# A change to a kernel

A Trainium2 kernel in raw Bass for eight cores. Each change is traced through the code before it is run; then its result is given, and at the end why.

## The inputs

From the reference program:

~~~python
kernel_name = 'mk_adaln_d1_jaxref_1024_5c5384'
~~~

The reference program's inputs, by name, type and shape, before any split over the cores:

~~~text
L0_attn_x: float32 [8, 4096, 1024]
L0_attn_W_qkv: float32 [1024, 3072]
L0_attn_b_qkv: float32 [3072]
L0_attn_ln_w: float32 [1024]
L0_attn_ln_b: float32 [1024]
L0_ffn_router_w: float32 [1024, 4]
L0_ffn_router_b: float32 [4]
L0_ffn_load_balancer: float32 [4]
L0_ffn_sw_w1: float32 [1024, 4096]
L0_ffn_sw_w3: float32 [1024, 4096]
L0_ffn_sw_w2: float32 [4096, 1024]
L0_ffn_me_eq_w: float32 [1024, 1024]
L0_ffn_me_eq_b: float32 [1024]
L0_ffn_me_wv: float32 [1024, 1024]
L0_ffn_me_bv: float32 [1024]
L0_ffn_me_wo: float32 [1024, 1024]
L0_ffn_me_bo: float32 [1024]
L0_ffn_me_c1w: float32 [1024, 2048]
L0_ffn_me_c1b: float32 [2048]
L0_ffn_me_c2w: float32 [2048, 1024]
L0_ffn_me_c2b: float32 [1024]
L0_ffn_ce_syn_w: float32 [1024, 1024]
L0_ffn_ce_syn_b: float32 [1024]
L0_ffn_ce_wv: float32 [1024, 1024]
L0_ffn_ce_bv: float32 [1024]
L0_ffn_ce_wo: float32 [1024, 1024]
L0_ffn_ce_bo: float32 [1024]
L0_ffn_ce_n1g: float32 [1024]
L0_ffn_ce_n1b: float32 [1024]
L0_ffn_ce_f1w: float32 [1024, 2048]
L0_ffn_ce_f1b: float32 [2048]
L0_ffn_ce_f2w: float32 [2048, 1024]
L0_ffn_ce_f2b: float32 [1024]
L0_ffn_ce_n2g: float32 [1024]
L0_ffn_ce_n2b: float32 [1024]
L0_ffn_ce_gen_w: float32 [1024, 1024]
L0_ffn_ce_gen_b: float32 [1024]
L0_ffn_ml_w1: float32 [1024, 4096]
L0_ffn_ml_b1: float32 [4096]
L0_ffn_ml_w2: float32 [4096, 1024]
L0_ffn_ml_b2: float32 [1024]
L0_c: float32 [8, 1024]
L0_wmod: float32 [1024, 6144]
~~~

## The kernel

This version passes the check below. Parts that the changes do not touch are left out, as marked.

~~~python
import contextlib
import itertools
import numpy as np
import ml_dtypes
import concourse.bass as bass
import concourse.mybir as mybir
from concourse.bass_utils import run_bass_kernel_spmd
F32 = mybir.dt.float32
BF16 = mybir.dt.bfloat16
AF = mybir.ActivationFunctionType
ALU = mybir.AluOpType
B, T, D = 8, 4096, 1024
# ... lines 13 to 25 left out
V_MLB1 = 23
# ... lines 27 to 33 stand in the diff
        self.value = {}
        self.counting = True
    def sig(self, sem, key=None, by=1):
        self.now[sem] = self.now.get(sem, 0) + by
        if key is not None:
            self.value[sem, key] = self.now[sem]
        return by
    def at(self, sem, key):
        return self.value.get((sem, key), 1) if self.counting else self.value[sem, key]
    def rewind(self):
        self.now = {}
# ... lines 45 to 57 left out
def build_nc():
# ... lines 59 to 65 left out
    for nm, n in SLOTS.items():
        dt_in(nm, [n, 128, SLOT])
    for nm in WHOLE:
# ... lines 69 to 85 left out
    def sbt(name, shape, dtype=F32):
        return es.enter_context(nc.sbuf_tensor(name, shape, dtype))
    with es:
# ... lines 89 to 95 left out
        hA = sbt("hA", [128, 8, 512], BF16)
        sT = sbt("sT", [128, 1536], BF16)
        xb = sbt("xb", [128, 4, 512], BF16)
        sq = sbt("sq", [128, 4, 512], BF16)
        var = sbt("var", [128, 2, 512])
# ... lines 101 to 104 left out
        stmp = sbt("stmp", [128, 4, 512], BF16)
# ... lines 106 to 110 left out
        sums = sbt("sums", [128, 128], BF16)
# ... lines 112 to 132 left out
        P = [es.enter_context(nc.psum_tensor(f"p{i}", [128, 512], F32)) for i in range(8)]
# ... lines 134 to 138 left out
        S = {n: es.enter_context(nc.semaphore(n)) for n in names}
        C = Counts()
        acc = accs[:, :].rearrange("p (fc t) -> p fc t", t=1024)
        hbuf = hbufs[:, :].rearrange("p (fc t) -> p fc t", t=1024)
        u = us[:, :].rearrange("p (k t) -> p k t", t=1024)
        xh = xzs[:, :].rearrange("p (fc t) -> p fc t", t=512)
# ... lines 145 to 152 left out
        kT, synL, mwo = matrix(acc16[:, 0:8192]), matrix(acc16[:, 8192:16384]), matrix(acc16[:, 8192:16384])
        cwv, e1t = matrix(us[:, 0:8192]), matrix(us[:, 0:8192])
        f1t, e2t = matrix(us[:, 8192:16384]), matrix(us[:, 8192:16384])
        mwv = matrix(hbufs[:, :])
        whole = {"kT": kT, "cwv": cwv, "synL": synL, "mwv": mwv, "mwo": mwo}
        image = {"m0": images(hbufs[:, :], 4), "m2": images(acc16[:, 0:8192], 4),
                 "m1": images(acc16[:, 0:16384], 8)}
        ckc, b2c, t1c, t1m, t2m, bqk = [bcol[:, i, :] for i in range(6)]
        c0c = bcol[:, 6, 0:1]
# ... lines 162 to 168 stand in the diff
            o = (ringpos.get(key, 0) % NSLOT) * SLOT
# ... lines 170 to 188 left out
        def tensor(t):
            turn = {"F": 0, "A": 0}
            frees = {}
            def claim(i, key):
                bank_of[key] = i
                if i in frees:
                    sem, k = frees[i]
                    t.wait_ge(S[sem], C.at(sem, k))
                return P[i]
# ... lines 198 to 221 left out
            def group(p, lhs, rhs, key, n=8, cols=slice(0, 512)):
# ... lines 223 to 252 stand in the diff
                                if i % 2 == 0:
                                    w = weights((hh, "m0", i // 2), 256)
# ... lines 255 to 265 left out
                            group(take("A", key, "dve"),
                                  lambda k: hA[:, k, tt * 128:(tt + 1) * 128],
                                  lambda k: held[k // 4][:, k % 4, :], key)
# ... lines 269 to 275 stand in the diff
                            for tt in range(4):
                                for k in range(8):
                                    m = t.matmul(p[:, tt:tt + 1],
# ... lines 279 to 286 stand in the diff
                            key = (hh, "s", j)
                            t.wait_ge(S["act"], C.at("act", (hh, "k", 7)))
                            group(take("A", key, "dve"),
# ... lines 290 to 297 stand in the diff
                            p = take("A", key, "act")
                            js = [j for j in (2, 5, 3, 4, 1, 0) if j in key_tiles(hh)]
                            for j in js:
                                lo, hi = span_of(j)
                                n = (hi - lo + 1) * 128
                                m = t.matmul(p[:, lo * 128:(hi + 1) * 128],
                                             vring[:, ring6(hh, j - 2), dc * 128:(dc + 1) * 128],
# ... lines 305 to 324 stand in the diff
                    if mc % 2 == 0:
# ... lines 326 to 332 left out
            def product(nm, lhs, rhs_of, blocks, work, steps, extra=None, by_parts=False):
                count = 0
                ringed = isinstance(rhs_of, str)
                for j in blocks:
                    if by_parts:
                        part_weight("kT", 0)
                    if ringed:
                        rhs = [weights((0, rhs_of, 2 * j + kh), 512) for kh in range(2)]
                    for m in range(8):
                        if by_parts and m % 2 == 0 and m:
                            part_weight("kT", m // 2)
                        key = (nm, j, m)
                        p = take("F", key, "act")
                        for k in range(8):
                            r = rhs[k // 4][:, k % 4, :] if ringed else rhs_of[:, k, half(j)]
                            mt = t.matmul(p[:], lhs[:, k, m * 128:(m + 1) * 128], r, start=k == 0,
                                          stop=k == 7 and extra is None)
                        if extra is not None:
                            for c in range(4):
                                mt = t.matmul(p[:, c * 128:(c + 1) * 128],
                                              extra[:, j * 4 + c, m * 128:(m + 1) * 128],
                                              identb[:], start=False, stop=c == 3)
                        mt.then_inc(S["mm"], C.sig("mm", key))
                        if count < steps:
                            next(work)
                            if (nm, 8 * j + m) in TWICE:
                                next(work)
                            count += 1
                    if ringed and rhs_of in COLUMN_OF:
                        nm_of, src = COLUMN_OF[rhs_of]
                        column((nm_of, j),
                               lambda m: [rhs[k // 4][:, k % 4, m * 128:(m + 1) * 128]
                                          for k in range(8)], src, 4)
                    if ringed:
                        release((0, rhs_of, 2 * j))
                        release((0, rhs_of, 2 * j + 1))
# ... lines 369 to 397 left out
            def run(work, steps):
                for s in range(steps):
# ... lines 400 to 406 stand in the diff
            part_weight("synL", 1)
            product("f1t", cwv, synL, range(1, 2), a, 1)
            t.wait_ge(S["act"], C.at("act", "silc"))
            modulation(0, 16)
            column("wkb", of_whole(kT), "bq", 8)
            column("t1c", of_whole(cwv), "bs", 8)
            key_constant()
            bias_rows()
            t.wait_ge(S["act"], C.at("act", ("f1t", 1, 7)))
            product("m2", f1t, "cwo", range(1), a, 6, synL)
# ... lines 417 to 423 stand in the diff
            product("e1t", mwv, "eqT", range(1, 2), a, 8)
            modulation(32, 40)
            column("t1m", of_whole(mwv), "be", 8)
# ... lines 427 to 437 stand in the diff
                if q + 1 < NQ:
# ... lines 439 to 505 left out
                def project(nm, nchunks, rhs, evac, first, between):
                    for c in range(nchunks):
                        if c % 2 == 0:
                            w = weights((q, nm, first + c // 2), 256)
                        off = (c % 2) * 128
                        for n in range(2):
                            key = (q, nm, first // 8, c, n)
                            group(take("F", key, evac), lambda k: w[:, k, off:off + 128],
                                  lambda k: rhs[:, k, half(n)], key)
# ... lines 515 to 546 stand in the diff
                project("f1", 16, z, "act", 0, nothing)
                for fc in range(8):
                    w = weights((q, "f2", fc), 128)
                    for n in range(2):
                        key = (q, "f2", 0, fc, n)
                        p = take("F", key, "dve")
                        for k in range(16):
# ... lines 554 to 556 left out
                            m = t.matmul(p[:], w[:, k, :], u[:, k, half(n)], start=k == 0,
# ... lines 558 to 565 stand in the diff
                out_stage("ml2", 0, ("act", "ml1"))
                project("ml1", 16, hbuf, "act", 8, nothing)
# ... lines 568 to 570 left out
        def scalar(s):
            def sig(key):
                return C.sig("act", key)
            def rstd_of(key, n):
                s.wait_ge(S["dve"], C.at("dve", key + ("var",)))
                s.activation(var[:, n, :], var[:, n, :], AF.Ln, bias=epsc[:, 0:1]).then_inc(
                    S["act"], sig(key + ("ln",)))
                s.wait_ge(S["act"], C.at("act", key + ("ln",)))
                s.activation(rstd[:, n, :], var[:, n, :], AF.Exp, scale=-0.5).then_inc(
                    S["act"], sig(key + ("rstd",)))
            def attention(hh):
                for st in range(STEPS):
# ... lines 583 to 613 stand in the diff
                                             P[bank_of[hh, "k", i]][
                                                 :, first * 128:(first + cnt) * 128].rearrange(
# ... lines 616 to 655 stand in the diff
                                         bias=modc[:, 24 + fc:25 + fc],
# ... lines 657 to 659 left out
            def product(nm, blocks, work, steps, image_of=None):
                count = 0
                for j in blocks:
                    for m in range(8):
                        key = (nm, j, m)
                        s.wait_ge(S["mm"], C.at("mm", key))
                        p = P[bank_of[key]][:]
                        if image_of is None:
                            out = image[nm][:, 2 * j:2 * j + 2, m, :]
                            p = p.rearrange("p (i n) -> p i n", n=256)
                        else:
                            out = image_of[:, m, half(j)]
                        s.activation(out, p, AF.Copy).then_inc(S["act"], sig(key))
                        if count < steps:
                            next(work)
                            if (nm, 8 * j + m) in TWICE:
                                next(work)
                            count += 1
            def store_images(nm, n, flat):
                s.wait_ge(S["act"], C.at("act", (nm, n // 2 - 1, 7)))
                s.dma_start(out=fused_sc[nm].rearrange("i p n -> p i n"),
                            in_=flat.rearrange("p (i n) -> p i n", i=n)).then_inc(S[nm + "st"], 16)
            def run(work, steps):
                for st in range(steps):
                    next(work)
# ... lines 685 to 689 left out
            s.wait_ge(S["const"], C.at("const", "all"))
# ... lines 691 to 697 stand in the diff
            product("m2", range(1), a, 6)
            product("m2", range(1, 2), a, 8)
            store_images("m2", 4, acc16[:, 0:8192])
# ... lines 701 to 713 stand in the diff
                S["act"], sig(("gate", 1)))
            def ffn(q):
# ... lines 716 to 718 left out
                def router(k):
# ... lines 720 to 723 left out
                    if 14 <= k <= 21:
# ... lines 725 to 729 left out
                        s.activation(grow[:, e, half(n)], P[bank_of[key]][:], AF.Copy).then_inc(
                            S["act"], sig(key))
                def evac(key, out, func, bias):
                    s.wait_ge(S["mm"], C.at("mm", key))
                    s.activation(out, P[bank_of[key]][:], func, bias=bias).then_inc(
                        S["act"], sig(key))
# ... lines 736 to 742 stand in the diff
                                         AF.Copy).then_inc(S["act"], sig((q, nm, n, "mb")))
                        if c == 3:
                            rstd_of((q, nm, n), n)
                for part in range(2):
                    for c in range(16):
                        for n in range(2):
# ... lines 749 to 754 left out
                            s.activation(stmp[:, i % 4, :], P[bank_of[key]][:], AF.Silu).then_inc(
# ... lines 756 to 793 left out
        def vector(v):
            def done(key):
                v.wait_ge(S["dve"], C.at("dve", key))
            def sig(key):
                return C.sig("dve", key)
            def attention(hh):
                def normalise(nm, pair, out):
                    if pair == 0:
                        v.wait_ge(S["act"], C.at("act", (hh, nm, "rstd")))
                    for fc in (2 * pair, 2 * pair + 1):
                        if fc >= 4:
                            v.wait_ge(S["act"], C.at("act", (hh, out, fc - 4)))
                        v.tensor_tensor(xb[:, fc % 4, :], xh[:, fc, :], P[6][:],
                                        ALU.subtract).then_inc(S["dve"], sig((hh, nm, "sub", fc)))
                    for fc in (2 * pair, 2 * pair + 1):
                        done((hh, nm, "sub", fc))
                        v.tensor_mul(xb[:, fc % 4, :], xb[:, fc % 4, :], rstd[:, 0, :]).then_inc(
                            S["dve"], sig((hh, nm, "mul", fc)))
                def variance(nm, after):
# ... lines 813 to 818 stand in the diff
                        if s == 0 and hh:
# ... lines 820 to 845 stand in the diff
                            n, o = (hi - lo + 1) * 128, (lo - (j - 2)) * 128
                            v.wait_ge(S["mm"], C.at("mm", (hh, "s", j)))
                            slot = ring6(hh, j - 2)
                            v.scalar_tensor_tensor(sT[:, S_AT[j]:S_AT[j] + n],
                                                   P[bank_of[hh, "s", j]][:, 0:n],
# ... lines 851 to 867 stand in the diff
                        if fc >= 3:
                            done((hh, "x1", fc - 3))
                        v.tensor_tensor(tmp, hA[:, fc, :], meanb[:, 0, :], ALU.subtract).then_inc(
# ... lines 871 to 875 left out
                        done((hh, "x1 mul", fc))
                        v.scalar_tensor_tensor(xh[:, fc, :], tmp,
# ... lines 878 to 887 stand in the diff
                v.tensor_copy(hl[:, :, 0], src).then_inc(S["dve"], sig(("high", nm)))
                done(("high", nm))
                v.tensor_tensor(hl[:, :, 1], src, hl[:, :, 0], ALU.subtract).then_inc(
                    S["dve"], sig(("hl", nm)))
            def column(key, out, first, nout):
# ... lines 893 to 896 left out
                else:
                    v.tensor_tensor(out, ps[:, 0:2 * nout:2], first, ALU.add).then_inc(
# ... lines 899 to 919 left out
            def run(work, steps):
                for s in range(steps):
                    next(work)
            v.memset(epsc[:], EPS).then_inc(S["dve"], sig("eps"))
            v.wait_ge(S["const"], C.at("const", "all"))
            v.tensor_scalar(sums[:], ones[:], RINV, None, ALU.mult).then_inc(S["dve"], sig("sums"))
            high_low("bk", vecs[:, V_BK, :])
# ... lines 927 to 933 stand in the diff
# ... lines 934 to 936 left out
            done("bqk")
            high_low("bqk", bqk)
            high_low("bs", vecs[:, V_SYNB, :])
            high_low("be", vecs[:, V_EQB, :])
            run(a, 1)
            modulation(0, 16)
            v.tensor_scalar_add(dcols[:, DC_CAPL:DC_CAPL + 8], modc[:, 8:16], 1.0).then_inc(
                S["dve"], sig("ca"))
            column("wkb", bcol[:, 7, :], None, 8)
            done("wkb")
# ... lines 947 to 951 left out
            v.tensor_copy(c0c, P[bank_of["c0"]][:, 0:1]).then_inc(S["dve"], sig("c0"))
            v.wait_ge(S["mm"], C.at("mm", "rb"))
            v.tensor_copy(rbl[:], P[bank_of["rb"]][:, 0:4]).then_inc(S["dve"], sig("rb"))
            for h in range(2):
                v.wait_ge(S["mm"], C.at("mm", ("bv", h)))
                v.tensor_copy(bvrows[:, half(h)], P[bank_of["bv", h]][:]).then_inc(
# ... lines 958 to 963 left out
            v.tensor_tensor(b2c, b2c, vecs[:, V_SYNB, :], ALU.add).then_inc(S["dve"], sig("b2 all"))
# ... lines 965 to 968 left out
# ... lines 969 to 975 stand in the diff
# ... lines 976 to 978 left out
            done("cb")
            column("t1m", t1m, vecs[:, V_MEBV, :], 8)
# ... lines 981 to 995 stand in the diff
# ... lines 996 to 1000 left out
                def add_waiting():
                    key, g, fc, n = waiting.pop()
                    done(key)
                    v.scalar_tensor_tensor(acc[:, fc, half(n)], gtmp[:, g, :],
                                           dcols[:, DC_GB + fc:DC_GB + fc + 1], acc[:, fc, half(n)],
                                           ALU.mult, ALU.add).then_inc(
# ... lines 1007 to 1045 left out
                def two(out, a, b, op, key):
# ... lines 1047 to 1097 left out
                            v.tensor_tensor(var[:, n, :], P[bank_of[q, nm, n, "meansq"]][:],
                                            var[:, n, :], ALU.subtract).then_inc(
                                S["dve"], sig((q, nm, n, "var")))
# ... lines 1101 to 1121 left out
                for part in range(2):
                    for c in range(16):
                        for n in range(2):
# ... lines 1125 to 1128 left out
                            v.tensor_mul(u[:, c, half(n)], stmp[:, i % 4, :],
                                         P[bank_of[q, "u3", part, c, n]][:]).then_inc(
# ... lines 1131 to 1134 left out
                            next(work, None)
# ... lines 1136 to 1148 stand in the diff
                        if fc >= 2:
                            done((q, "n1", "pair", fc // 2 - 1, n))
                        v.tensor_mul(sq[:, 2 * n + fc % 2, :], z[:, fc, half(n)],
                                     z[:, fc, half(n)]).then_inc(
                            S["dve"], sig((q, "n1", "sq", fc, n)))
# ... lines 1154 to 1160 stand in the diff
                for fc in range(8):
                    for n in range(2):
                        key = (q, "f2", 0, fc, n)
                        v.wait_ge(S["mm"], C.at("mm", key))
                        v.scalar_tensor_tensor(z[:, fc, half(n)], P[bank_of[key]][:],
                                               vecs[:, V_F2B, fc:fc + 1], z[:, fc, half(n)],
                                               ALU.add, ALU.add).then_inc(S["dve"], sig(key))
# ... lines 1168 to 1174 stand in the diff
                    for n in range(2):
# ... lines 1176 to 1285 left out
def _host_inputs(inputs):
# ... lines 1287 to 1309 left out
    shared = dict(
        wmod=_columns(inputs["L0_wmod"], 8, 256),
        qT=_columns(wqkv[:, 0:1024].T, 4, 512), kT=_columns(wqkv[:, 1024:2048].T, 8, 256),
        wv=_columns(wqkv[:, 2048:3072], 4, 512),
        cwv=whole(f["ce_wv"]),
        synL=_columns(f["ce_syn_w"].T, 8, 512), cwo=_columns(f["ce_wo"], 4, 512),
# ... lines 1316 to 1342 left out
~~~

## The check

Each version is built for the chip and then run in the instruction-level simulator with its race detector on. The run must end, and the outputs must be finite and agree with the reference within bounds. A version can fail by a data race, a semaphore race, a deadlock, NaN or inf, wrong values, a read of memory that it has not written, or a refusal by the build. The simulator fills memory that was never written with NaN and refuses most reads of bytes that still belong to an earlier tile.

## Change 1, to the kernel above

~~~diff
--- before.py
+++ after.py
@@ -27,7 +27,9 @@
 DC_CAPL, DC_CBPL, DC_GA, DC_GB, DC_GW, DC_GB2 = 0, 8, 16, 24, 32, 40
 NSLOT = 8
 SLOT = 2048
-STEPS = 48
+STEPS = 42
+TREE = [0, 1, 1, 2, 1, 2, 2, 3]
+FOLD = {1: [(0, 1)], 3: [(1, 2), (0, 1)], 5: [(1, 2)], 7: [(2, 3), (1, 2), (0, 1)]}
 class Counts:
     def __init__(self):
         self.now = {}
@@ -162,7 +164,8 @@
         BHL = {"bk": 0, "bq": 1, "bqk": 2, "bs": 3, "t1c": 4, "be": 5, "t1m": 6, "t2m": 7}
         def half(n):
             return slice(n * 512, (n + 1) * 512)
-        TWICE = {("m1", i) for i in (18, 19, 28, 29, 30, 31)}
+        PROJ = [0, 3, 6, 9, 12, 14, 16]
+        TWICE = {("m1", i) for i in (17, 28, 30, 31)}
         loads, ringpos = [], {}
         bank_of = {}
         def wview(key, n):
@@ -223,30 +226,24 @@
                 for k in range(n):
                     m = t.matmul(p[:, cols], lhs(k), rhs(k), start=k == 0, stop=k == n - 1)
                 m.then_inc(S["mm"], C.sig("mm", key))
-            def stat(key, i, n, mean_rhs, sq_rhs, bm, bq):
-                if i == 0:
-                    claim(bm, key + ("mean",))
-                    claim(bq, key + ("meansq",))
-                if mean_rhs is not None:
-                    t.matmul(P[bm][:], sums[:], mean_rhs[0], start=i == 0, stop=mean_rhs[1])
-                t.matmul(P[bq][:], sums[:], sq_rhs, start=i == 0, stop=i == n - 1).then_inc(
-                    S["mm"], C.sig("mm", key + ("stat", i)))
+            def stat(key, bm, bq, mean, square):
+                claim(bm, key + ("mean",))
+                claim(bq, key + ("meansq",))
+                t.matmul(P[bm][:], sums[:], mean, start=True, stop=True)
+                t.matmul(P[bq][:], sums[:], square, start=True, stop=True).then_inc(
+                    S["mm"], C.sig("mm", key + ("stat",)))
+            def half_stat(hh, nm):
+                t.wait_ge(S["dve"], C.at("dve", (hh, nm, "folded")))
+                stat((hh, nm), 6, 7, xb[:, 0, :], sq[:, 0, :])
+                frees[6] = ("act", (hh, nm, "mb")) if nm == "lna" else ("dve", (hh, nm, "sub", 7))
+                frees[7] = ("dve", (hh, nm, "var"))
             def attention(hh):
                 held = {}
                 for s in range(STEPS):
-                    if 1 <= s <= 4:
-                        for fc in (2 * s - 2, 2 * s - 1):
-                            t.wait_ge(S["act"], C.at("act", (hh, "ln1", "sq", fc)))
-                            pair = None
-                            if fc % 2 == 0:
-                                t.wait_ge(S["dve"], C.at("dve", (hh, "ln1", "xb", fc // 2)))
-                                pair = xb[:, fc // 2, :], fc == 6
-                            stat((hh, "ln1"), fc, 8, pair, sq[:, fc % 4, :], 6, 7)
-                        if s == 4:
-                            frees[6] = ("dve", (hh, "ln1", "sub", 7))
-                            frees[7] = ("dve", (hh, "ln1", "var"))
-                    if 13 <= s <= 16:
-                        for i in range(4 * (s - 13), 4 * (s - 13) + 4):
+                    if s == 4:
+                        half_stat(hh, "ln1")
+                    if 10 <= s <= 15:
+                        for i in range(PROJ[s - 10], PROJ[s - 9]):
                             if i == 0:
                                 t.wait_ge(S["act"], C.at("act", (hh, "h1", 7)))
                             if i < 8:
@@ -269,7 +266,7 @@
                             if tt == 3:
                                 release((hh, "wv", 2 * dv))
                                 release((hh, "wv", 2 * dv + 1))
-                        if s == 16:
+                        if s == 15:
                             key = (hh, "keyb")
                             t.wait_ge(S["dve"], C.at("dve", "wkb16"))
                             p = take("A", key, "dve")
@@ -279,8 +276,8 @@
                                                  hA[:, k, tt * 128:(tt + 1) * 128],
                                                  wkb[:, k:k + 1], start=k == 0, stop=k == 7)
                             m.then_inc(S["mm"], C.sig("mm", key))
-                    if 17 <= s <= 19:
-                        for j in (2 * s - 34, 2 * s - 33):
+                    if 16 <= s <= 18:
+                        for j in (2 * s - 32, 2 * s - 31):
                             if j not in key_tiles(hh):
                                 continue
                             lo, hi = span_of(j)
@@ -290,8 +287,8 @@
                                   lambda k: kring[:, ring6(hh, j - 2), k, :],
                                   lambda k: hA[:, k, lo * 128:(hi + 1) * 128], key,
                                   cols=slice(0, (hi - lo + 1) * 128))
-                    if 20 <= s <= 23:
-                        for dc in (2 * s - 40, 2 * s - 39):
+                    if 19 <= s <= 22:
+                        for dc in (2 * s - 38, 2 * s - 37):
                             if dc == 0:
                                 t.wait_ge(S["dve"], C.at("dve", (hh, "s", 5)))
                             key = (hh, "o", dc)
@@ -305,20 +302,10 @@
                                              sT[:, S_AT[j]:S_AT[j] + n],
                                              start=j == js[0], stop=j == js[-1])
                             m.then_inc(S["mm"], C.sig("mm", key))
-                    if 22 <= s <= 25:
-                        for fc in (2 * s - 44, 2 * s - 43):
-                            t.wait_ge(S["dve"], C.at("dve", (hh, "lna", "sq", fc)))
-                            stat((hh, "lna"), fc, 8, (hA[:, fc, :], fc == 7), sq[:, fc % 4, :], 6, 7)
-                        if s == 25:
-                            frees[6] = ("act", (hh, "lna", "mb"))
-                            frees[7] = ("dve", (hh, "lna", "var"))
-                    if 31 <= s <= 38:
-                        fc = s - 31
-                        t.wait_ge(S["act"], C.at("act", (hh, "ln2", "sq", fc)))
-                        stat((hh, "ln2"), fc, 8, (xb[:, fc % 4, :], fc == 7), sq[:, fc % 4, :], 6, 7)
-                        if fc == 7:
-                            frees[6] = ("dve", (hh, "ln2", "sub", 7))
-                            frees[7] = ("dve", (hh, "ln2", "var"))
+                    if s == 24:
+                        half_stat(hh, "lna")
+                    if s == 35:
+                        half_stat(hh, "ln2")
                     yield
             def modulation(first, last):
                 for mc in range(first, last):
@@ -400,7 +387,7 @@
                     next(work)
             a = itertools.chain(attention(0), attention(1))
             product("m0", kT, "qT", range(1), a, 0, None, True)
-            product("m0", kT, "qT", range(1, 2), a, 8)
+            product("m0", kT, "qT", range(1, 2), a, 5)
             whole_weight("cwv")
             part_weight("synL", 0)
             product("f1t", cwv, synL, range(1), a, 0)
@@ -417,7 +404,7 @@
             ahead("mwv")
             product("m2", f1t, "cwo", range(1, 2), a, 8, synL)
             modulation(16, 24)
-            run(a, 4)
+            run(a, 1)
             whole_weight("mwv")
             product("e1t", mwv, "eqT", range(1), a, 8)
             modulation(24, 32)
@@ -427,11 +414,10 @@
             whole_weight("mwo")
             t.wait_ge(S["act"], C.at("act", ("e1t", 1, 7)))
             product("e2t", mwo, e1t, range(1), a, 5)
-            product("e2t", mwo, e1t, range(1, 2), a, 8)
+            product("e2t", mwo, e1t, range(1, 2), a, 6)
             column("t2m", of_whole(mwo), "t1m", 8)
             t.wait_ge(S["act"], C.at("act", ("e2t", 1, 7)))
             product("m1", e2t, "c1", range(4), a, 32)
-            run(a, 2)
             modulation(40, 48)
             def ffn(q):
                 work = iter(())
@@ -515,32 +501,26 @@
                         if c % 2 == 1:
                             release((q, nm, first + c // 2))
                         between(c)
-                def norm_stat(nm, p):
+                def norm_stat(nm):
                     for n in range(2):
-                        t.wait_ge(S["dve"], C.at("dve", (q, nm, "pair", p, n)))
+                        t.wait_ge(S["dve"], C.at("dve", (q, nm, "folded", n)))
                         bm, bq = (6, 7) if n == 0 else (4, 5)
-                        stat((q, nm, n), p, 4, (xb[:, n, :], p == 3), xb[:, 2 + n, :], bm, bq)
-                        if p == 3:
-                            frees[bm] = ("act", (q, nm, n, "mb"))
-                            frees[bq] = ("dve", (q, nm, n, "var"))
+                        stat((q, nm, n), bm, bq, xb[:, n, :], xb[:, 2 + n, :])
+                        frees[bm] = ("act", (q, nm, n, "mb"))
+                        frees[bq] = ("dve", (q, nm, n, "var"))
                 for part in range(2):
                     e0_hidden(part)
                     out_stage("w2", part, ("dve", "u"))
                 for left in work:
                     pass
-                def stats_behind(nm):
-                    def between(c):
-                        if c in (2, 4, 6):
-                            norm_stat(nm, c // 2 - 1)
-                    return between
                 def last_stat(nm):
                     def between(c):
                         if c == 0:
-                            norm_stat(nm, 3)
+                            norm_stat(nm)
                     return between
                 def nothing(c):
                     return None
-                project("m2", 8, hbuf, "act", 0, stats_behind("n1"))
+                project("m2", 8, hbuf, "act", 0, nothing)
                 project("m1", 16, hbuf, "act", 0, last_stat("n1"))
                 out_stage("c2", 0, ("act", "m1"))
                 t.wait_ge(S["dve"], C.at("dve", (q, "n1", "out", 7, 1)))
@@ -558,8 +538,6 @@
                                          stop=k == 15)
                         m.then_inc(S["mm"], C.sig("mm", key))
                     release((q, "f2", fc))
-                    if fc in (2, 4, 6):
-                        norm_stat("n2", fc // 2 - 1)
                 project("ml1", 16, hbuf, "act", 0, last_stat("n2"))
                 t.wait_ge(S["dve"], C.at("dve", (q, "n2", "out", 7, 1)))
                 project("gen", 8, z, "dve", 0, nothing)
@@ -583,31 +561,31 @@
                     if st <= 3:
                         s.wait_ge(S[f"xload{st}"], 16 * (hh + 1))
                         for fc in (2 * st, 2 * st + 1):
-                            if fc >= 4:
-                                s.wait_ge(S["mm"], C.at("mm", (hh, "ln1", "stat", fc - 4)))
-                            s.activation(sq[:, fc % 4, :], xh[:, fc, :], AF.Square).then_inc(
+                            if fc in (2, 4, 6):
+                                s.wait_ge(S["dve"], C.at("dve", (hh, "ln1", "sq fold", fc - 1)))
+                            s.activation(sq[:, TREE[fc], :], xh[:, fc, :], AF.Square).then_inc(
                                 S["act"], sig((hh, "ln1", "sq", fc)))
-                    if st == 5:
-                        s.wait_ge(S["mm"], C.at("mm", (hh, "ln1", "stat", 7)))
+                    if st == 4:
+                        s.wait_ge(S["mm"], C.at("mm", (hh, "ln1", "stat")))
                         s.activation(var[:, 0, :], P[6][:], AF.Square).then_inc(
                             S["act"], sig((hh, "ln1", "msq")))
-                    if st == 7:
+                    if st == 5:
                         rstd_of((hh, "ln1"), 0)
-                    if 9 <= st <= 12:
-                        if st == 9 and hh == 0:
+                    if 6 <= st <= 9:
+                        if st == 6 and hh == 0:
                             s.wait_ge(S["dve"], C.at("dve", "ca"))
-                        if st == 9 and hh:
+                        if st == 6 and hh:
                             s.wait_ge(S["h2st"], 16 * (hh if hh == 1 else hh - 1))
-                        for fc in (2 * st - 18, 2 * st - 17):
+                        for fc in (2 * st - 12, 2 * st - 11):
                             s.wait_ge(S["dve"], C.at("dve", (hh, "ln1", "mul", fc)))
                             s.activation(hA[:, fc, :], xb[:, fc % 4, :], AF.Identity,
                                          bias=modc[:, fc:fc + 1],
                                          scale=dcols[:, DC_CAPL + fc:DC_CAPL + fc + 1]).then_inc(
                                 S["act"], sig((hh, "h1", fc)))
-                    if 13 <= st <= 14:
-                        if st == 13 and hh == 0:
+                    if 10 <= st <= 12:
+                        if st == 10 and hh == 0:
                             s.wait_ge(S["dve"], C.at("dve", ("ck", 1)))
-                        for i in range(4 * (st - 13), 4 * (st - 13) + 4):
+                        for i in range(PROJ[st - 10], min(8, PROJ[st - 9])):
                             s.wait_ge(S["mm"], C.at("mm", (hh, "k", i)))
                             for first, cnt, slot in segments(hh):
                                 s.activation(kring[:, slot:slot + cnt, i, :],
@@ -616,40 +594,40 @@
                                                  "p (s t) -> p s t", t=128),
                                              AF.Identity, bias=ckc[:, i:i + 1]).then_inc(
                                     S["act"], sig((hh, "k", i)))
-                    if 20 <= st <= 23:
-                        for dc in (2 * st - 40, 2 * st - 39):
+                    if 19 <= st <= 22:
+                        for dc in (2 * st - 38, 2 * st - 37):
                             s.wait_ge(S["mm"], C.at("mm", (hh, "o", dc)))
                             s.activation(hA[:, dc, :], P[bank_of[hh, "o", dc]][:], AF.Copy).then_inc(
                                 S["act"], sig((hh, "o", dc)))
-                    if st == 26:
-                        s.wait_ge(S["mm"], C.at("mm", (hh, "lna", "stat", 7)))
+                    if st == 24:
+                        s.wait_ge(S["mm"], C.at("mm", (hh, "lna", "stat")))
                         s.activation(var[:, 0, :], P[6][:], AF.Square).then_inc(
                             S["act"], sig((hh, "lna", "msq")))
                         s.activation(meanb[:, 0, :], P[6][:], AF.Copy).then_inc(
                             S["act"], sig((hh, "lna", "mb")))
-                    if st == 28:
+                    if st == 25:
                         rstd_of((hh, "lna"), 0)
-                    if 30 <= st <= 37:
-                        fc = st - 30
+                    if 26 <= st <= 33:
+                        fc = st - 26
                         s.wait_ge(S["dve"], C.at("dve", (hh, "x1", fc)))
-                        if fc >= 4:
-                            s.wait_ge(S["mm"], C.at("mm", (hh, "ln2", "stat", fc - 4)))
-                        s.activation(xb[:, fc % 4, :], xh[:, fc, :], AF.Copy).then_inc(
+                        if fc in (2, 4, 6):
+                            s.wait_ge(S["dve"], C.at("dve", (hh, "ln2", "sq fold", fc - 1)))
+                        s.activation(xb[:, TREE[fc], :], xh[:, fc, :], AF.Copy).then_inc(
                             S["act"], sig((hh, "ln2", "xb", fc)))
-                        s.activation(sq[:, fc % 4, :], xh[:, fc, :], AF.Square).then_inc(
+                        s.activation(sq[:, TREE[fc], :], xh[:, fc, :], AF.Square).then_inc(
                             S["act"], sig((hh, "ln2", "sq", fc)))
-                    if st == 39:
-                        s.wait_ge(S["mm"], C.at("mm", (hh, "ln2", "stat", 7)))
+                    if st == 35:
+                        s.wait_ge(S["mm"], C.at("mm", (hh, "ln2", "stat")))
                         s.activation(var[:, 0, :], P[6][:], AF.Square).then_inc(
                             S["act"], sig((hh, "ln2", "msq")))
-                    if st == 41:
+                    if st == 36:
                         rstd_of((hh, "ln2"), 0)
-                    if st == 43 and hh == 0:
+                    if st == 37 and hh == 0:
                         s.wait_ge(S["dve"], C.at("dve", "cb"))
-                    if st == 43 and hh == 1:
+                    if st == 37 and hh == 1:
                         s.wait_ge(S["mm"], C.at("mm", "t1m"))
-                    if 43 <= st <= 46:
-                        for fc in (2 * st - 86, 2 * st - 85):
+                    if 37 <= st <= 40:
+                        for fc in (2 * st - 74, 2 * st - 73):
                             s.wait_ge(S["dve"], C.at("dve", (hh, "ln2", "mul", fc)))
                             out = hbuf[:, fc, half(1)] if hh == 1 else hA[:, fc, :]
                             s.activation(out, xb[:, fc % 4, :], AF.Identity,
@@ -691,7 +669,7 @@
             s.activation(silc[:], cfm[:], AF.Silu).then_inc(S["act"], sig("silc"))
             a = itertools.chain(attention(0), attention(1))
             product("m0", range(1), a, 0)
-            product("m0", range(1, 2), a, 8)
+            product("m0", range(1, 2), a, 5)
             store_images("m0", 4, hbufs[:, :])
             product("f1t", range(1), a, 0, f1t)
             product("f1t", range(1, 2), a, 1, f1t)
@@ -701,13 +679,12 @@
             s.wait_ge(S["dve"], C.at("dve", ("mod", 23)))
             s.activation(gsign[:, 1, :], modc[:, 16:24], AF.Abs).then_inc(
                 S["act"], sig(("gate", 0)))
-            run(a, 4)
+            run(a, 1)
             product("e1t", range(2), a, 16, e1t)
             product("e2t", range(1), a, 5, e2t)
-            product("e2t", range(1, 2), a, 8, e2t)
+            product("e2t", range(1, 2), a, 6, e2t)
             s.wait_ge(S["m2st"], 16)
             product("m1", range(4), a, 32)
-            run(a, 2)
             store_images("m1", 8, acc16[:, 0:16384])
             s.wait_ge(S["dve"], C.at("dve", ("mod", 47)))
             s.activation(gsign[:, 3, :], modc[:, 40:48], AF.Abs).then_inc(
@@ -736,7 +713,7 @@
                 def norm(nm, c):
                     for n in range(2):
                         if c == 1:
-                            s.wait_ge(S["mm"], C.at("mm", (q, nm, n, "stat", 3)))
+                            s.wait_ge(S["mm"], C.at("mm", (q, nm, n, "stat")))
                             s.activation(var[:, n, :], P[bank_of[q, nm, n, "mean"]][:],
                                          AF.Square).then_inc(S["act"], sig((q, nm, n, "msq")))
                             s.activation(meanb[:, n, :], P[bank_of[q, nm, n, "mean"]][:],
@@ -813,6 +790,16 @@
                     v.wait_ge(S["act"], C.at("act", (hh, nm, after)))
                     v.tensor_tensor(var[:, 0, :], P[7][:], var[:, 0, :], ALU.subtract).then_inc(
                         S["dve"], sig((hh, nm, "var")))
+                def fold(nm, buf, what, fc):
+                    for to, other in FOLD[fc]:
+                        v.tensor_tensor(buf[:, to, :], buf[:, to, :], buf[:, other, :],
+                                        ALU.add).then_inc(S["dve"], sig((hh, nm, what, fc)))
+                        done((hh, nm, what, fc))
+                def fold_squares(nm, fc):
+                    v.wait_ge(S["act"], C.at("act", (hh, nm, "sq", fc)))
+                    fold(nm, sq, "sq fold", fc)
+                    if fc == 7:
+                        C.value["dve", (hh, nm, "folded")] = C.now["dve"]
                 for s in range(STEPS):
                     if s <= 3:
                         v.wait_ge(S[f"xload{s}"], 16 * (hh + 1))
@@ -820,26 +807,35 @@
                             v.wait_ge(S["act"], C.at("act", (hh - 1, "h2", 7)))
                         v.tensor_tensor(xb[:, s, :], xh[:, 2 * s, :], xh[:, 2 * s + 1, :],
                                         ALU.add).then_inc(S["dve"], sig((hh, "ln1", "xb", s)))
-                    if s == 6:
+                        if s in (1, 3):
+                            done((hh, "ln1", "xb", s))
+                            v.tensor_tensor(xb[:, s - 1, :], xb[:, s - 1, :], xb[:, s, :],
+                                            ALU.add).then_inc(S["dve"], sig((hh, "ln1", "xb2", s)))
+                        if s == 3:
+                            done((hh, "ln1", "xb2", s))
+                            v.tensor_tensor(xb[:, 0, :], xb[:, 0, :], xb[:, 2, :],
+                                            ALU.add).then_inc(S["dve"], sig((hh, "ln1", "xb4")))
+                        fold_squares("ln1", 2 * s + 1)
+                    if s == 4:
                         variance("ln1", "msq")
-                    if 8 <= s <= 11:
-                        normalise("ln1", s - 8, "h1")
-                    if 15 <= s <= 16:
-                        for i in range(4 * (s - 15), 4 * (s - 15) + 4):
+                    if 6 <= s <= 9:
+                        normalise("ln1", s - 6, "h1")
+                    if 12 <= s <= 15:
+                        for i in range(max(0, PROJ[s - 10] - 8), PROJ[s - 9] - 8):
                             dv, tt = i // 4, i % 4
                             v.wait_ge(S["mm"], C.at("mm", (hh, "v", i)))
                             v.tensor_add(vring[:, ring6(hh, tt), half(dv)],
                                          P[bank_of[hh, "v", i]][:], bvrows[:, half(dv)]).then_inc(
                                 S["dve"], sig((hh, "v", i)))
-                    if s == 16:
+                    if s == 15:
                         v.wait_ge(S["mm"], C.at("mm", (hh, "keyb")))
                         for first, cnt, slot in segments(hh):
                             v.tensor_scalar(keyb[:, slot:slot + cnt],
                                             P[bank_of[hh, "keyb"]][:, first:first + cnt], c0c, None,
                                             ALU.add).then_inc(S["dve"], sig((hh, "keyb")))
-                    if 17 <= s <= 19:
+                    if 16 <= s <= 18:
                         done((hh, "keyb"))
-                        for j in (2 * s - 34, 2 * s - 33):
+                        for j in (2 * s - 32, 2 * s - 31):
                             if j not in key_tiles(hh):
                                 continue
                             lo, hi = span_of(j)
@@ -851,17 +847,29 @@
                                                    keyb[:, slot:slot + 1], mask[:, o:o + n],
                                                    ALU.add, ALU.mult).then_inc(
                                 S["dve"], sig((hh, "s", j)))
-                    if 21 <= s <= 24:
-                        for fc in (2 * s - 42, 2 * s - 41):
+                    if 20 <= s <= 23:
+                        two = (2 * s - 40, 2 * s - 39)
+                        for fc in two:
                             v.wait_ge(S["act"], C.at("act", (hh, "o", fc)))
-                            if fc >= 4:
-                                v.wait_ge(S["mm"], C.at("mm", (hh, "lna", "stat", fc - 4)))
-                            v.tensor_mul(sq[:, fc % 4, :], hA[:, fc, :], hA[:, fc, :]).then_inc(
+                            v.tensor_mul(sq[:, TREE[fc], :], hA[:, fc, :], hA[:, fc, :]).then_inc(
                                 S["dve"], sig((hh, "lna", "sq", fc)))
-                    if s == 27:
+                        to = TREE[two[0]]
+                        v.tensor_tensor(xb[:, to, :], hA[:, two[0], :], hA[:, two[1], :],
+                                        ALU.add).then_inc(S["dve"], sig((hh, "lna", "xb", two[1])))
+                        done((hh, "lna", "sq", two[1]))
+                        fold("lna", sq, "sq fold", two[1])
+                        done((hh, "lna", "xb", two[1]))
+                        for to, other in FOLD[two[1]][1:]:
+                            v.tensor_tensor(xb[:, to, :], xb[:, to, :], xb[:, other, :],
+                                            ALU.add).then_inc(
+                                S["dve"], sig((hh, "lna", "xb fold", two[1])))
+                            done((hh, "lna", "xb fold", two[1]))
+                        if s == 23:
+                            C.value["dve", (hh, "lna", "folded")] = C.now["dve"]
+                    if s == 24:
                         variance("lna", "mb")
-                    if 29 <= s <= 36:
-                        fc = s - 29
+                    if 26 <= s <= 33:
+                        fc = s - 26
                         if fc == 0:
                             v.wait_ge(S["act"], C.at("act", (hh, "lna", "rstd")))
                         tmp = sT[:, (fc % 3) * 512:(fc % 3 + 1) * 512]
@@ -878,10 +886,15 @@
                                                dcols[:, DC_GB2 + fc:DC_GB2 + fc + 1], xh[:, fc, :],
                                                ALU.add, ALU.add).then_inc(
                             S["dve"], sig((hh, "x1", fc)))
-                    if s == 40:
+                    if s in (28, 30, 32, 34):
+                        fc = s - 27
+                        v.wait_ge(S["act"], C.at("act", (hh, "ln2", "xb", fc)))
+                        fold("ln2", xb, "xb fold", fc)
+                        fold_squares("ln2", fc)
+                    if s == 35:
                         variance("ln2", "msq")
-                    if 42 <= s <= 45:
-                        normalise("ln2", s - 42, "h2")
+                    if 37 <= s <= 40:
+                        normalise("ln2", s - 37, "h2")
                     yield
             def high_low(nm, src):
                 hl = bhl[:, BHL[nm]]
@@ -927,7 +940,7 @@
             high_low("bq", vecs[:, V_BQ, :])
             a = itertools.chain(attention(0), attention(1))
             column(("ck", 0), ckc[:, 0:4], None, 4)
-            run(a, 8)
+            run(a, 5)
             column(("ck", 1), ckc[:, 4:8], None, 4)
             v.tensor_mul(bqk, vecs[:, V_BQ, :], vecs[:, V_BK, :]).then_inc(S["dve"], sig("bqk"))
             v.tensor_copy(rrbf, rrow).then_inc(S["dve"], sig("rrbf"))
@@ -969,7 +982,7 @@
             v.tensor_mul(dcols[:, DC_GB2:DC_GB2 + 8], dcols[:, DC_GA:DC_GA + 8],
                          vecs[:, V_LNB, :]).then_inc(S["dve"], sig("gates"))
             done("gates")
-            run(a, 4)
+            run(a, 1)
             run(a, 8)
             modulation(24, 32)
             run(a, 8)
@@ -981,15 +994,14 @@
             done("t1m")
             high_low("t1m", t1m)
             run(a, 5)
-            run(a, 8)
+            run(a, 6)
             column("t2m", t2m, vecs[:, V_MEBO, :], 8)
             done("t2m")
             high_low("t2m", t2m)
             for j in range(4):
-                run(a, (8, 8, 10, 12)[j])
+                run(a, (8, 8, 9, 11)[j])
                 column(("b1", j), b1c[:, 4 * j:4 * j + 4],
                        vecs[:, V_C1B0 + j // 2, 4 * (j % 2):4 * (j % 2) + 4], 4)
-            run(a, 2)
             modulation(40, 48)
             gate_column(1, 40, DC_GB)
             def ffn(q):
@@ -1136,13 +1148,25 @@
                     out_stage("w2", part, 0, None)
                 for left in work:
                     pass
-                def pair(nm, p, n):
-                    if p:
-                        v.wait_ge(S["mm"], C.at("mm", (q, nm, n, "stat", p - 1)))
-                    v.tensor_tensor(xb[:, n, :], z[:, 2 * p, half(n)], z[:, 2 * p + 1, half(n)],
-                                    ALU.add).then_inc(S["dve"], sig((q, nm, "pair sum", p, n)))
-                    v.tensor_tensor(xb[:, 2 + n, :], sq[:, 2 * n, :], sq[:, 2 * n + 1, :],
-                                    ALU.add).then_inc(S["dve"], sig((q, nm, "pair", p, n)))
+                def pair(nm, p):
+                    for n in range(2):
+                        out = stmp[:, n, :] if p else xb[:, n, :]
+                        v.tensor_tensor(out, z[:, 2 * p, half(n)], z[:, 2 * p + 1, half(n)],
+                                        ALU.add).then_inc(S["dve"], sig((q, nm, "pair sum", p, n)))
+                        out = sq[:, 2 * n, :] if p else xb[:, 2 + n, :]
+                        v.tensor_tensor(out, sq[:, 2 * n, :], sq[:, 2 * n + 1, :],
+                                        ALU.add).then_inc(S["dve"], sig((q, nm, "pair", p, n)))
+                    if p == 0:
+                        return
+                    for n in range(2):
+                        done((q, nm, "pair sum", p, n))
+                        v.tensor_tensor(xb[:, n, :], xb[:, n, :], stmp[:, n, :],
+                                        ALU.add).then_inc(S["dve"], sig((q, nm, "sum", p, n)))
+                        done((q, nm, "pair", p, n))
+                        v.tensor_tensor(xb[:, 2 + n, :], xb[:, 2 + n, :], sq[:, 2 * n, :],
+                                        ALU.add).then_inc(S["dve"], sig((q, nm, "pair", p, n)))
+                        if p == 3:
+                            C.value["dve", (q, nm, "folded", n)] = C.now["dve"]
                 for fc in range(8):
                     for n in range(2):
                         v.wait_ge(S["act"], C.at("act", (q, "m2", 0, fc, n)))
@@ -1154,7 +1178,7 @@
                     if fc % 2:
                         for n in range(2):
                             done((q, "n1", "sq", fc, n))
-                            pair("n1", fc // 2, n)
+                        pair("n1", fc // 2)
                 for c in range(16):
                     norm("n1", c, V_N1G, V_N1B)
                 out_stage("c2", 0, 1, V_C2B)
@@ -1168,7 +1192,7 @@
                     if fc % 2:
                         for n in range(2):
                             v.wait_ge(S["act"], C.at("act", (q, "n2", "sq", fc, n)))
-                            pair("n2", fc // 2, n)
+                        pair("n2", fc // 2)
                 for c in range(16):
                     norm("n2", c, V_N2G, V_N2B)
                 for fc in range(8):
~~~

### Trace

1. The diff, in order.
   - Constants: `STEPS` 48 to 42; new `TREE`, `FOLD`, `PROJ`; `TWICE` now names 17, 28, 30, 31.
   - PE: `stat` becomes one mean and one square matmul; `half_stat` uses P[6], P[7], `xb[:, 0]`, `sq[:, 0]`; attention steps renumbered; step counts 8 to 5, 4 to 1, 8 to 6, last 2 dropped; `norm_stat` runs once per norm on banks 6, 7, 4, 5.
   - ACT: squares and copies go to `TREE[fc]`, waiting on DVE "sq fold"; steps renumbered; "stat" keys lose their index.
   - DVE: `fold`, `fold_squares`, "xb2"/"xb4", lna folds, ln2 folds; run counts; `pair` accumulates in `xb` through `stmp` and `sq`.

2. Do the engines consume equal step counts?
   - PE: 5+1+6+8+1+8+8+5+6+(32+4) = 84 = 2·42.
   - ACT: 5+1+6+8+1+16+5+6+36 = 84.
   - DVE, printed: 5+1+1+8+8+5+6+(8+8+9+11) = 70. The old printed calls sum to 82 of 96, so unseen lines hold 14, and 70+14 = 84.
   - `TWICE` puts one extra in j=2 (17) and three in j=3 (28, 30, 31), matching 9 and 11. Half 0 ends after 5+1+6+8+1+16+5 = 42, at the end of e2t j=0, as before (48). The counts agree.

3. Does the tree sum all eight chunks?
   - fc 0,1 go to slots 0,1; (0,1).
   - fc 2,3 go to 1,2; (1,2),(0,1).
   - fc 4,5 go to 1,2; (1,2) leaves 4+5 in slot 1.
   - fc 6,7 go to 2,3; (2,3),(1,2),(0,1) leaves everything in slot 0.
   - lna's `xb` adds each pair straight into `TREE[two[0]]` = 0,1,1,2 and skips the first fold: `FOLD[3][1:]` = (0,1), `FOLD[7][1:]` = (1,2),(0,1). Complete.
   - ln1's four xb: xb0+=xb1, xb2+=xb3, xb0+=xb2. Complete.

4. Can ACT overwrite a slot that DVE is still folding? ACT waits at fc 2, 4, 6 on "sq fold" fc-1. `sig` repeats that key, so another engine reads the last value, after the whole fold list. fc=3 writes slot 2, which no fold of this norm reads before it; fc=5 reuses slot 2 after ACT waited for fold 3; fc=6 rewrites slot 2 after fold 5; fc=7 writes slot 3, read only by the previous norm. In ln2 the xb fold precedes the square fold on DVE, so the same wait covers `xb`. Closed.

5. Is DVE read-after-write covered? The Trainium skill's VectorE page says DRAIN does not make it safe. Each fold ends in `done((hh, nm, what, fc))`, and in the emitting pass `C.at` gives the value just set. ln1 calls `done` for "xb" and "xb2"; lna for "sq", each fold, and "xb". "xb4" needs no `done`: its reader is PE, which waits on "folded", taken from `C.now` after the last square fold and therefore above it.

6. Reuse across norms.
   - lna writes `xb` after waiting on act "o", later in ACT's count than the h1 reads. Its `sq` writes follow DVE's ln1 variance, which waited on msq and so on PE's stat.
   - ln2's ACT writes follow the lna "stat" wait and "x1" waits, past DVE's folds.
   - normalise rewrites `xb[:, 0]` after rstd, so after stat.
   - Half 1's `xb` waits for (0,"h2",7); its `sq` follows ACT's ln2 stat wait.
   - P[6], P[7]: the claims wait on sub 7 or mb, and on var. Between claims ACT reads bank 6 while DVE reads bank 7, so no collision.

7. Does a step wait on a later one?
   - Step 4: PE needs DVE step 3; ACT msq needs PE; DVE variance needs ACT. ACT step 5 gives rstd; DVE step 6 uses it.
   - ln2: DVE s=28 folds fc=1, produced by ACT step 27; ACT step 28 (fc=2) waits on that fold and on x1 fc 2, which DVE issues earlier in step 28. Last fold s=34 needs ACT fc=7, step 33; PE stat is step 35. No cycle.
   - Outside conditions: "ca" at step 6 follows DVE steps 0..5; ("ck",1) precedes step 10; "gates" precedes step 20; "cb" follows steps 21..36 and ACT wants it at 37.

8. `PROJ`: steps 10..15 take i = 0-2, 3-5, 6-8, 9-11, 12-13, 14-15. ACT copies k 0-2, 3-5, 6-7. DVE adds v 0, 1-3, 4-5, 6-7, then keyb at 15. Each consumer is in its producer's step, so a third `take("A")` is freed by evacuations that have no later dependency. An odd start (i=3, 9) needs `w` or `held` from an earlier yield; generator locals survive, and release comes with the last use. The lines that fill `held` are left out; the release at `tt == 3` fits a load at `tt == 0`.

9. Ring of 8: in half 0, m2 j=1 holds 2 cwo, 1 m0 and 4 wv loads, seven. In half 1, m1 j=0 takes 2+4+2 = 8; the ninth load, c1 j=1, needs the first one's release, which comes earlier on PE. No deadlock.

10. FFN `pair`: p=0 writes `xb[:, n]` and `xb[:, 2+n]`; p=1..3 write `stmp[:, n]` and `sq[:, 2n]`, then add. `done` on "pair sum" and "pair" precedes each add and, being a higher count, covers the previous accumulation. The second `sig` of "pair" makes `done((q, "n1", "pair", ...))` cover the last `sq` read; ACT's n2 wait is left out, but the key still exists.
    Could `stmp` clash with ACT's Silu? DVE read every Silu result earlier in its own order, and ACT's next Silu follows n2's rstd, whose "var" comes after the folds. Other uses of `stmp` are not printed.

11. `norm_stat` now claims at c=0 of m1 and ml1, where the last partial stat already stood, after all inputs are evacuated. ACT waits on the renamed "stat" key; frees of mb and var remain.

12. Values: sums are bf16, with at most three rounded adds on a path, then fp32 averaging over 128 partitions in PSUM. Errors near 2^-9 that average out should stay within bounds. Operands are bf16 SBUF `tensor_tensor`, legal on VectorE.

13. No fault was found. The riskiest new access is ACT rewriting `xb`/`sq` tree slots during DVE folds, closed by the "sq fold" waits at fc 2, 4, 6. Residual risk lies in unseen lines that might use `stmp` or old stat keys. The forecast is that it passes.

Verdict before the run: it passes the check (chance of passing: 80 in 100).

### Result

The version passed the check. It also gave the right result on a Trainium2 chip.

## Why change 1 passed

A near version deadlocked:

~~~text
DeadlockException: Deadlock detected!
simulate(): machine quiescent with 5 timeline(s) still parked — deadlock:
  Core 0: PE waits for ACT, ACT waits for DVE, DVE waits for PE.
  Core 0: PE is stuck at I-394 (EventSemaphore, just before kernel.py:335): act (Sem101) is 38 and must be >= 41. ACT I-22835 (Activation, kernel.py:581) would add 1, but comes 2 instructions after I-22833, where ACT is stuck; 1624 more instructions would add to it.
[cut]
~~~

From that version to this one:

~~~diff
--- before.py
+++ after.py
@@ -393,5 +393,5 @@
             product("f1t", cwv, synL, range(1), a, 0)
             part_weight("synL", 1)
-            product("f1t", cwv, synL, range(1, 2), a, 2)
+            product("f1t", cwv, synL, range(1, 2), a, 1)
             t.wait_ge(S["act"], C.at("act", "silc"))
             modulation(0, 16)
@@ -405,5 +405,5 @@
             product("m2", f1t, "cwo", range(1, 2), a, 8, synL)
             modulation(16, 24)
-            run(a, 3)
+            run(a, 1)
             whole_weight("mwv")
             product("e1t", mwv, "eqT", range(1), a, 8)
@@ -414,5 +414,5 @@
             whole_weight("mwo")
             t.wait_ge(S["act"], C.at("act", ("e1t", 1, 7)))
-            product("e2t", mwo, e1t, range(1), a, 2)
+            product("e2t", mwo, e1t, range(1), a, 5)
             product("e2t", mwo, e1t, range(1, 2), a, 6)
             column("t2m", of_whole(mwo), "t1m", 8)
@@ -673,5 +673,5 @@
             store_images("m0", 4, hbufs[:, :])
             product("f1t", range(1), a, 0, f1t)
-            product("f1t", range(1, 2), a, 2, f1t)
+            product("f1t", range(1, 2), a, 1, f1t)
             product("m2", range(1), a, 6)
             product("m2", range(1, 2), a, 8)
@@ -680,7 +680,7 @@
             s.activation(gsign[:, 1, :], modc[:, 16:24], AF.Abs).then_inc(
                 S["act"], sig(("gate", 0)))
-            run(a, 3)
+            run(a, 1)
             product("e1t", range(2), a, 16, e1t)
-            product("e2t", range(1), a, 2, e2t)
+            product("e2t", range(1), a, 5, e2t)
             product("e2t", range(1, 2), a, 6, e2t)
             s.wait_ge(S["m2st"], 16)
@@ -952,5 +952,5 @@
             high_low("bs", vecs[:, V_SYNB, :])
             high_low("be", vecs[:, V_EQB, :])
-            run(a, 2)
+            run(a, 1)
             modulation(0, 16)
             v.tensor_scalar_add(dcols[:, DC_CAPL:DC_CAPL + 8], modc[:, 8:16], 1.0).then_inc(
@@ -983,5 +983,5 @@
                          vecs[:, V_LNB, :]).then_inc(S["dve"], sig("gates"))
             done("gates")
-            run(a, 3)
+            run(a, 1)
             run(a, 8)
             modulation(24, 32)
@@ -994,5 +994,5 @@
             done("t1m")
             high_low("t1m", t1m)
-            run(a, 2)
+            run(a, 5)
             run(a, 6)
             column("t2m", t2m, vecs[:, V_MEBO, :], 8)
~~~

The schedule could most easily break at ACT's `s.wait_ge(S["dve"], C.at("dve", "ca"))` in step 6 of half 0. On DVE, "ca" follows `modulation(0, 16)`, which PE issues only after f1t block 1. ACT must therefore reach step 6 only after the f1t evacuations whose banks PE needs to finish that block and issue the modulation. Five steps in m0 and `product("f1t", range(1, 2), a, 1, f1t)` consume steps 0 to 5, so step 6 falls in m2, behind that modulation on PE.

The near version asked for two f1t steps, putting step 6 after the second evacuation of f1t block 1. ACT then waited for "ca", DVE for PE's modulation (the message gives only that DVE waits for PE, so this pair is likely) and PE for a bank that ACT's later evacuations free. The message fits: the `hA` Identity activation is 2 instructions past the point where ACT is stuck, and the "ca" and "mul" waits stand before it. PE stands just before a product matmul, with act at 38 where 41 is needed.

The deciding rule comes from the code: each engine steps its own `attention` generator, with the same step numbers, in program order, so a step may not precede the work its waits need. The fold reuse is held by the "sq fold" waits.

The trace in hindsight. Step 7 decided it: "ca" at step 6 follows DVE steps 0..5; it left out the half of the cycle through PE's banks and ACT's evacuations.

Step 4, "read only by the previous norm", is false for ln2's `xb` slot 3: lna's sums use slots 0 to 2, and the earlier reader is ACT's own h1 activation.

Step 12, "at most three rounded adds on a path", is false for the FFN `pair`: p=0 takes its pair add and three accumulations, four. Its "Operands are bf16" is not shown for `xh` and `z`, whose declarations are left out.

Step 6, "ACT reads bank 6 while DVE reads bank 7", is incomplete: in ln1 and ln2 `normalise` has DVE read P[6] as well, and its wait on "rstd" puts that after ACT's read.

Step 2's remaining 14 DVE steps, step 8's bank turn, step 9's ring counts and step 10's doubts about `stmp` and ACT's n2 wait rested on left-out lines. The pass and the chip result settle that they did no harm here.

To carry over. When the steps of an interleaved generator are renumbered, find for each step that waits on outside work the product it now lands in, and check that no engine needs that product's later evacuations to produce the awaited value.
